# Graph attention layer with eight heads over a 6144-node adjacency matrix

A Trainium2 kernel in raw Bass, and a series of changes to it. Each change is traced through the code, then its result is given.

The kernel computes eight-head graph attention: `project_and_scan` projects `x` into `table` and scans adjacency rows into neighbour lists, `plan` places those lists, and `attend_edges` gathers and sums over the listed edges. In `attend_edges` the vector loop runs unit by unit through `score_edges`, `weigh`, `normalise` and `finish`, while the PE does `look_up`, `fold` and `sum_rows`. For the late tiles, `fold` packs adjacency words into PSUM, `top` keeps 24 keys, the largest eight of each of three column ranges, and `pick` decodes them into neighbour numbers. `count_late` compares listed degrees with adjacency sums and sets flags; `dense_attention` is a full masked softmax over all columns. Engines are ordered by hand-counted semaphores such as `folded`, `topped`, `picked`, `sides_done` and `weights`.

## The inputs

The reference program's inputs, by name, type and shape:

~~~text
x: float32 [6144, 512]
adj: int32 [6144, 6144]
L0_gnn_W: float32 [8, 512, 64]
L0_gnn_a1: float32 [8, 64]
L0_gnn_a2: float32 [8, 64]
~~~

## The kernel

This version passes the check below. Parts that the changes do not touch are left out, as marked.

~~~python
import concourse.bass as bass
from concourse import mybir
from contextlib import ExitStack
F32 = mybir.dt.float32
BF16 = mybir.dt.bfloat16
I32 = mybir.dt.int32
ALU = mybir.AluOpType
ACT = mybir.ActivationFunctionType
AX = mybir.AxisListType
P = 128
N = 6144
D = 512
H = 8
F = 64
HF = H * F
TILES = N // P
KC = D // P
TABLE = HF + H
EPS = 1e-5
ALPHA = 0.2
NEG_BIG = -9e15
FLAG_SPREAD = 60.0
STEP = 1 << 14
INFO = 2 + 2 * H
GROUP = 1024
GROUPS = N // GROUP
XB = 6
EARLY = 30
HALF = N // 2
COPY_TILES, COPY_ROWS = 2, 8
COPIED = tuple(range(0, 22, COPY_TILES)) + (46,)
PACK = 4
FP8 = mybir.dt.float8e4
PAIRS = 4
WORDS = HALF // (2 * PAIRS)
UNIT = 1472
LIFT = UNIT * 2 * sum(8 ** k for k in range(PAIRS))
KEYS = 24
CHOICES = KEYS * 2 * PAIRS
LATE = TILES - EARLY
PICK_STEPS = 8
# ... lines 42 to 80 left out
VISITS = make_visits()
V = len(VISITS)
SLOTS = {"A": 40, "B": 24, "C": 16}
COUNT = {"A": 8, "B": 12, "C": 36}
FIRST = {"A": 0, "B": 8, "C": 20}
SEGMENTS = max(len(v.segments) for v in VISITS)
LAYOUTS = {1: even_shares(16), 2: even_shares(8), 12: even_shares(4)}
DIRECT = max(v.direct for v in VISITS)
WIDEST = 10
EARLY_VISITS = next(k for k, v in enumerate(VISITS) if v.tile >= EARLY)
EARLY_KINDS = (("A", 0, 8), ("B", 8, 20), ("C", 20, EARLY_VISITS))
# ... lines 92 to 113 left out
UNITS = make_units()
U = len(UNITS)
GROUPED = [u for u in UNITS if u.last]
BLOCKS = max(u.blocks for u in UNITS)
RESTS = max(u.rests for u in UNITS)
# ... lines 119 to 215 left out
def by_byte(array, first, segments):
    return array[:, 8 * PACK * first:8 * PACK * (first + segments)].rearrange("p (b w) -> p b w", b=PACK)
# ... lines 218 to 264 left out
def setup(nc, sb, x, adj, W, a1, a2):
    with ExitStack() as ctx:
        a_rows = ctx.enter_context(nc.sbuf_tensor("a_rows", [P, 2, H, F], F32))
        product = ctx.enter_context(nc.sbuf_tensor("product", [P, 2, 2, H, F], F32))
        w_loaded, a_loaded, ones_set = (ctx.enter_context(nc.semaphore(n)) for n in ("w_loaded", "a_loaded", "ones_set"))
        product_done, folded = (ctx.enter_context(nc.semaphore(n)) for n in ("product_done", "folded"))
        block = ctx.enter_context(nc.Block())
        @block.sync
        def _(sp):
            sp.dma_start(sb["x_rows"][:, 0], x[0:P]).then_inc(sb["x_loaded"][0], 16)
            sp.dma_start(a_rows[:, 0], broadcast_rows(a1)).then_inc(a_loaded, 16)
            sp.dma_start(a_rows[:, 1], broadcast_rows(a2)).then_inc(a_loaded, 16)
            for kc in range(KC):
                sp.dma_start(sb["W"][:, kc, :].rearrange("p (h f) -> p h f", h=H),
                             W[:, kc * P:(kc + 1) * P, :].rearrange("h p f -> p h f")).then_inc(w_loaded, 16)
            for u in range(1, 3):
                sp.dma_start(sb["x_rows"][:, u], x[u * P:(u + 1) * P]).then_inc(sb["x_loaded"][u], 16)
            load_adj(sp, sb, adj, 0)
            load_adj(sp, sb, adj, 1)
            for u in range(3, XB):
                sp.dma_start(sb["x_rows"][:, u], x[u * P:(u + 1) * P]).then_inc(sb["x_loaded"][u], 16)
            for i in range(2, 6):
                load_adj(sp, sb, adj, i)
        @block.gpsimd
        def _(pool):
            nc.gpsimd.memset(sb["ones"][:], 1.0).then_inc(ones_set, 1)
            pool.wait_ge(ones_set, 1)
            nc.gpsimd.affine_select(out=sb["ident"][:], in_=sb["ones"][:], compare_op=ALU.is_equal, fill=0.0,
                                    base=0, pattern=[[-1, P]], channel_multiplier=1)
            nc.gpsimd.iota(sb["digits"][:], [[1, N]], base=1, channel_multiplier=0, allow_small_or_imprecise_dtypes=True)
            for t, segments in LAYOUTS.items():
                for _, first, count in shares_of(t):
                    for b in range(PACK):
                        for s in range(count):
                            nc.gpsimd.memset(by_byte(sb["bases"][t], first, count)[:, b, 8 * s:8 * s + 8], float(1 + b + segments[first + s][0]))
            nc.gpsimd.memset(sb["eight"][:], 8.0)
            nc.gpsimd.memset(sb["below_one"][:], -0.5)
        @block.vector
        def _(dve):
            def fold(kc):
                dve.wait_ge(product_done, kc + 1)
                nc.vector.tensor_reduce(sb["Wa"][:, kc, :], product[:, kc % 2].rearrange("p a h f -> p (a h) f"),
                                        AX.X, ALU.add).then_inc(folded, 1)
            dve.wait_ge(a_loaded, 32)
            for kc in range(KC):
                dve.wait_ge(w_loaded, 16 * KC)
                if kc >= 2:
                    dve.wait_ge(folded, kc - 1)
                nc.vector.tensor_tensor(product[:, kc % 2], sb["W"][:, kc, :].rearrange("p (h f) -> p h f", h=H)
                                        .unsqueeze(1).to_broadcast([P, 2, H, F]), a_rows[:], ALU.mult).then_inc(product_done, 1)
                if kc >= 1:
                    fold(kc - 1)
            fold(KC - 1)
def count_early(nc, dve, sb, crowd_done, shares, filled, counted):
    E, n = EARLY_VISITS, [0]
    used = {kind: sb["used" + kind] for kind, _, _ in EARLY_KINDS}
    degree, listed, empty, rising, in_slots, in_rows = (sb[name] for name in ("degree", "listed", "empty", "rising_col", "in_slots", "in_rows"))
    def did(ins):
        n[0] += 1
        ins.then_inc(counted, 1)
    def settle():
        dve.wait_ge(counted, n[0])
    dve.wait_ge(crowd_done, shares)
    dve.wait_ge(sb["cut_step"], cut_count(EARLY))
    dve.wait_ge(sb["checked"], 2 * EARLY)
    for kind, v0, v1 in EARLY_KINDS:
        did(nc.vector.tensor_scalar(used[kind][:], sb["info" + kind][:, 0:v1 - v0, 0:SLOTS[kind]], 0.0, None, ALU.is_gt))
# ... lines 332 to 353 left out
def project_and_scan(nc, sb, x, adj, table, out):
    x_rows, x_loaded = sb["x_rows"], sb["x_loaded"]
    HB = 3
# ... lines 357 to 369 left out
    with ExitStack() as ctx:
        def buf(name, shape, dtype=F32):
            return ctx.enter_context(nc.sbuf_tensor(name, shape, dtype))
        def psum(name, shape):
            return ctx.enter_context(nc.psum_tensor(name, shape, F32))
        def sem(name):
            return ctx.enter_context(nc.semaphore(name))
# ... lines 377 to 394 left out
        def _(sp):
            for t in range(TILES):
                if t >= 1:
                    sp.wait_ge(h_copied, t)
                    sp.dma_start(table[(t - 1) * P + 1:t * P + 1], h_rows[:, (t - 1) % HB]).then_inc(stored[(t - 1) % HB], 16)
                if t + XB < TILES:
                    sp.wait_ge(norm_done, t + 1)
                    sp.dma_start(x_rows[:, t % XB], x[(t + XB) * P:(t + XB + 1) * P]).then_inc(x_loaded[t % XB], 16)
                for i in range(6, 2 * EARLY + 3):
                    if act_round[occupant(i)] == t:
                        load_adj(sp, sb, adj, i)
                if t % 2 == 0 and 1 <= t // 2 <= len(COPIED):
                    copy_nodes(sp, sb, x, out, COPIED[t // 2 - 1])
            sp.wait_ge(h_copied, TILES)
            sp.dma_start(table[(TILES - 1) * P + 1:N + 1], h_rows[:, (TILES - 1) % HB]).then_inc(stored[(TILES - 1) % HB], 16)
            for u in range(HB):
                sp.wait_ge(stored[u], 16 * (TILES // HB))
# ... lines 412 to 521 left out
        def _(pe):
            def turn(t):
                if t < TILES:
                    pe.wait_ge(norm_done, t + 1)
                    if t >= 2:
                        pe.wait_ge(normedT_done, t - 1)
                    for kc in range(KC):
                        mm = nc.tensor.transpose(psT[:, t % 2, kc], normed[:, t % 2, kc * P:(kc + 1) * P], sb["ident"][:])
                    mm.then_inc(transposed, 1)
            def project(t):
                pe.wait_ge(normedT_done, t + 1)
                if t >= 2:
                    pe.wait_ge(h_copied, t - 1)
                for kc in range(KC):
                    nc.tensor.matmul(psH[:, t % 2], normedT[:, t % 2, kc], sb["W"][:, kc], start=(kc == 0), stop=(kc == KC - 1))
                    mm = nc.tensor.matmul(psS[:, t % 2, 0:2 * H], normedT[:, t % 2, kc], sb["Wa"][:, kc],
                                          start=(kc == 0), stop=(kc == KC - 1))
                mm.then_inc(projected, 1)
            turn(0)
            for t in range(TILES):
                turn(t + 1)
                project(t)
        @block.gpsimd
        def _(pool):
# ... lines 546 to 555 left out
            def spread(t):
# ... lines 557 to 562 left out
                nc.gpsimd.tensor_tensor(gap[:, t, 1:2], gap[:, t, 0:1], gap[:, t, 0:1], ALU.mult).then_inc(moment_step, 1)
                pool.wait_ge(moment_step, 4 * t + 3)
                nc.gpsimd.tensor_tensor(gap[:, t, 2:3], gap[:, t, 1:2], weight_of_gap[:], ALU.mult).then_inc(moment_step, 1)
                pool.wait_ge(moment_step, 4 * t + 4)
                nc.gpsimd.tensor_tensor(squares[:, t:t + 1], both[:, t, 2:3], gap[:, t, 2:3], ALU.add).then_inc(squares_done, 1)
            def offset(t):
                if t >= TILES:
                    return
                pool.wait_ge(rstd_done, t + 1)
                nc.gpsimd.tensor_tensor(scaled[:, t:t + 1], both[:, t, 1:2], rstd[:, t:t + 1], ALU.mult).then_inc(scaled_done, 1)
                pool.wait_ge(scaled_done, t + 1)
                nc.gpsimd.tensor_tensor(shift[:, t:t + 1], scaled[:, t:t + 1], minus_half[:], ALU.mult).then_inc(shift_done, 1)
            def add_up(t):
                pool.wait_ge(h_copied, t + 1)
                if t >= 1:
                    pool.wait_ge(added, t)
                nc.gpsimd.tensor_tensor(sb["node_sum"][:], sb["node_sum"][:], h_rows[:, t % HB, 0:HF], ALU.add).then_inc(added, 1)
            for t in range(3):
# ... lines 581 to 589 left out
def plan(nc, sb, table):
    E, kinds = EARLY_VISITS, EARLY_KINDS
    with ExitStack() as ctx:
        def buf(name, shape, dtype=F32):
            return ctx.enter_context(nc.sbuf_tensor(name, shape, dtype))
        def sem(name):
            return ctx.enter_context(nc.semaphore(name))
# ... lines 597 to 601 left out
        psA = ctx.enter_context(nc.psum_tensor("psA", [P, 512], F32))
        psB = ctx.enter_context(nc.psum_tensor("psB", [P, 512], F32))
        psC = ctx.enter_context(nc.psum_tensor("psC2", [P, 512], F32))
        psD = ctx.enter_context(nc.psum_tensor("psD2", [P, 512], F32))
# ... lines 606 to 609 left out
        @block.gpsimd
        def _(pool):
            nc.gpsimd.memset(mean_row[:, 1], 0.0)
            nc.gpsimd.affine_select(out=sb["earlier"][:], in_=sb["ones"][:], compare_op=ALU.is_gt, fill=0.0,
                                    base=0, pattern=[[1, P]], channel_multiplier=-1).then_inc(made, 1)
            nc.gpsimd.iota(sb["row_no"][:], [[0, 1]], base=1, channel_multiplier=1, allow_small_or_imprecise_dtypes=True).then_inc(made, 1)
            nc.gpsimd.memset(sb["two_ones"], 1.0)
            nc.gpsimd.iota(sb["word_no"], [[WORDS // 2, 2], [0, WORDS // 2]], base=0, channel_multiplier=0,
                           allow_small_or_imprecise_dtypes=True).then_inc(made, 1)
            pool.wait_ge(made, 3)
            nc.gpsimd.iota(sb["word_no"][0:1], [[0, 2], [1, WORDS // 2]], base=0, channel_multiplier=0, allow_small_or_imprecise_dtypes=True)
            for half, first, count in ((0, 0, KEYS * 2 // 3), (1, KEYS * 2 // 3, KEYS // 3)):
                nc.gpsimd.iota(sb["origin"][:, first:first + count], [[0, count], [2 * WORDS, PAIRS], [1, 2]],
                               base=HALF * half + 1 + 2 * LIFT, channel_multiplier=0, allow_small_or_imprecise_dtypes=True)
            for k in range(PAIRS):
                nc.gpsimd.memset(sb["masks"][:, k, 0:1], 1 << 3 * k)
                nc.gpsimd.memset(sb["masks"][:, k, 1:2], 6 << 3 * k)
        @block.scalar
        def _(act):
            for k in range(PAIRS):
                nc.scalar.activation(sb["digit"][:, k], sb["ident"][:], ACT.Copy, scale=float(2 ** (25 + 3 * k)))
        @block.vector
        def _(dve):
            n = [0]
            def did(ins):
                n[0] += 1
                ins.then_inc(step, 1)
            def settle():
                dve.wait_ge(step, n[0])
# ... lines 639 to 662 left out
            did(nc.vector.scalar_tensor_tensor(bound[:].rearrange("p t h -> p (t h)"), raw[:].rearrange("p t h -> p (t h)"), ALPHA,
                                               raw[:].rearrange("p t h -> p (t h)"), ALU.mult, ALU.max))
            dve.wait_ge(made, 2)
            settle()
            for kind, v0, v1 in kinds:
# ... lines 668 to 694 left out
        def _(pe):
            pe.wait_ge(made, 1)
            nc.tensor.matmul(psA[:, 0:E], sb["earlier"][:], listed[:], start=True, stop=True)
            nc.tensor.matmul(psB[:, 0:E], sb["ones"][:], listed[:], start=True, stop=True).then_inc(summed, 1)
            pe.wait_ge(most_ready, 1)
            nc.tensor.transpose(psC[0:H, 0:P], most[:, 0:H], sb["ident"][:])
            nc.tensor.transpose(psC[0:H, P:2 * P], most[:, H:2 * H], sb["ident"][:]).then_inc(summed, 1)
            pe.wait_ge(extremes_ready, 1)
            nc.tensor.matmul(psD[:, 0:2 * H], sb["ones"][0:H, :], ext[:], start=True, stop=True).then_inc(summed, 1)
            nc.tensor.matmul(psC[:, 0:HF], sb["ones"][:], sb["node_sum"][:], start=True, stop=True).then_inc(summed, 1)
        @block.sync
        def _(sp):
            sp.wait_ge(mean_ready, 1)
            sp.dma_start(table[N + 1:N + 2], mean_row[:, 0]).then_inc(stored, 16)
            sp.dma_start(table[0:1], mean_row[:, 1]).then_inc(stored, 16)
            sp.wait_ge(stored, 32)
def attend_edges(nc, sb, x, adj, table, out):
    AHEAD, TURNS, RING, LOW = 3, 4, 36, HF // 2
    late = next(u for u, w in enumerate(UNITS) if w.tile >= EARLY)
    COUNTED = LATE
    assert COUNTED <= late - 6
    act_round = [(i - 1) // 2 for i in range(2 * LATE)]
    E = next(k for k, v in enumerate(VISITS) if v.tile >= EARLY)
# ... lines 718 to 728 left out
    with ExitStack() as ctx:
        def buf(name, shape, dtype=F32):
            return ctx.enter_context(nc.sbuf_tensor(name, shape, dtype))
        def psum(name, shape):
            return ctx.enter_context(nc.psum_tensor(name, shape, F32))
        def sem(name):
            return ctx.enter_context(nc.semaphore(name))
# ... lines 736 to 745 left out
        score = buf("score", [P, 3, BLOCKS, H])
        recip, agg = buf("recip", [P, 2, H]), buf("agg", [P, 2, 2, HF])
        result = buf("result", [P, 4, 2, HF])
        used, degree, half, listed, empty = (buf(n, [P, LV] + more) for n, more in (
            ("late_used", [SLOTS["C"]]), ("late_degree", []), ("late_half", []), ("late_listed", []), ("late_empty", [])))
        rising, late_sums, worst, flag_f = buf("late_rising", [P, LV, DIRECT]), buf("late_sums", [P, LV]), buf("worst", [P, 1]), buf("flag_f", [1, 1])
        psC, psP = psum("psC", [P, 512]), psum("psP", [P, 2, 3, 512])
        psW = psum("psW", [P, 64, H])
        keys, code, word = buf("word_keys", [P, 2, KEYS]), buf("code", [P, KEYS], I32), buf("word", [P, KEYS])
        places, hits = buf("word_columns", [P, KEYS, 2 * PAIRS]), buf("hits", [P, KEYS, 2 * PAIRS], I32)
        gathered = [sem(f"gathered{u}") for u in range(AHEAD)]
        x_added, stored, laid = ([sem(f"{n}{u}") for u in range(4)] for n in ("x_added", "out_stored", "out_added"))
        made = sem("counted")
        squared, owners, looked_up, facts_done = sem("squared"), sem("owners"), sem("looked_up"), sem("facts_done")
        sides_done = sem("sides_done")
# ... lines 761 to 774 left out
        def landed(u):
            return 16 * sum(w.blocks for w in UNITS[u % AHEAD:u + 1:AHEAD])
        def looked(array, w, more=INFO):
            width = w.slots + more
            return array[:, 0:w.rests * width].rearrange("p (q c) -> p q c", c=width)
# ... lines 780 to 788 left out
        @block.gpsimd
        def _(pool):
            nc.gpsimd.iota(edge_no[:], [[1, longest * P]], base=0, channel_multiplier=0, allow_small_or_imprecise_dtypes=True).then_inc(made, 1)
            nc.gpsimd.iota(list_no[:], [[P, longest]], base=0, channel_multiplier=1, allow_small_or_imprecise_dtypes=True).then_inc(made, 1)
            nc.gpsimd.memset(rising[:], 0.0).then_inc(late_cleared, 1)
            def add_x(g):
                w, o = GROUPED[g], g % 4
                pool.wait_ge(bent, g + 1)
                if lies_in_output(w):
                    if g == 0:
                        pool.wait_ge(sb["copied"], 16 * len(COPIED))
                    nc.gpsimd.dma_start(ot[:, w.tile:w.tile + w.tiles], result[:, o, 0:w.tiles], accum_op=ALU.add).then_inc(laid[o], 16)
                else:
                    nc.gpsimd.dma_start(result[:, o, 0:w.tiles], xt[:, w.tile:w.tile + w.tiles], accum_op=ALU.add).then_inc(x_added[o], 16)
            for u, w in enumerate(UNITS):
                k = u % AHEAD
                if u >= AHEAD:
                    pool.wait_ge(shifted, u - AHEAD + 1)
                if node_old[u] >= 0:
                    pool.wait_ge(summed, node_old[u] + 1)
# ... lines 809 to 825 left out
        def _(sp):
            for u in range(U):
                for i in range(2 * EARLY + 3, 2 * TILES):
                    if max(0, act_round[i - 3 - 2 * EARLY]) == u:
                        load_adj(sp, sb, adj, i)
            for k in range(4):
                sp.wait_ge(stored[k], 16 * sum(not lies_in_output(w) for w in GROUPED[k::4]))
                sp.wait_ge(laid[k], 16 * sum(lies_in_output(w) for w in GROUPED[k::4]))
# ... lines 834 to 899 left out
        def _(dve):
            dve.wait_ge(made, 2)
            def own(u):
                if u >= U:
                    return
                w = UNITS[u]
                for i, v in enumerate(w.parts):
                    span = slice(i * w.rest * P, (i + 1) * w.rest * P)
                    dve.wait_ge(squared, owned[u] + i + 1)
                    nc.vector.tensor_scalar(owner[:, u % 2, span], owner[:, u % 2, span], sb["half_sq"][:, v:v + 1],
                                            None, ALU.is_lt).then_inc(owners, 1)
            def front(u):
# ... lines 912 to 929 left out
                with nc.allow_low_precision(reason="whole numbers, of which one at most is not zero"):
                    nc.vector.tensor_reduce(column[:, u % AHEAD, 0:q], pick, AX.X, ALU.add).then_inc(columns, 1)
            def turn(u):
                if u >= U:
                    return
                w = UNITS[u]
                q, s = w.rests, w.slots
                if u >= TURNS:
                    dve.wait_ge(summed, u - TURNS + 1)
                dve.wait_ge(facts_done, u + 1)
                nc.vector.tensor_tensor(to_row[:, u % TURNS, 0:q], edge_no[:, 1:P + 1].unsqueeze(1).to_broadcast([P, q, P]),
                                        looked(facts[:, u % AHEAD], w, 2)[:, :, s + 1:s + 2].to_broadcast([P, q, P]),
                                        ALU.is_equal).then_inc(turned, 1)
            def score_edges(u):
                w = UNITS[u]
                k, b, n0 = u % AHEAD, w.blocks, node_at[u]
                dve.wait_ge(gathered[k], landed(u))
                dve.wait_ge(sides_done, u + 1)
                nc.vector.tensor_tensor(score[:, 0, 0:b], nodes[:, n0:n0 + b, HF:TABLE], sides[:, k, 0:b, 0:H], ALU.add).then_inc(added_s, 1)
                dve.wait_ge(added_s, u + 1)
                nc.vector.scalar_tensor_tensor(score[:, 1, 0:b], score[:, 0, 0:b], ALPHA, score[:, 0, 0:b],
                                               ALU.mult, ALU.max).then_inc(leaky, 1)
                dve.wait_ge(leaky, u + 1)
                if u >= 1:
                    dve.wait_ge(weights_kept, u)
                nc.vector.tensor_tensor(score[:, 2, 0:b], score[:, 1, 0:b], sides[:, k, 0:b, H:2 * H], ALU.subtract).then_inc(shifted, 1)
            def weigh(u):
                w = UNITS[u]
                n0 = node_at[u]
                dve.wait_ge(weights, u + 1)
                for lo, hi in ((0, w.directs), (w.directs, w.blocks)):
                    rows = by_head(nodes[:, n0 + lo:n0 + hi, 0:HF])
                    nc.vector.tensor_tensor(rows, rows, psW[:, lo:hi].unsqueeze(3).to_broadcast([P, hi - lo, H, F]),
                                            ALU.mult).then_inc(weighted, 1)
            def normalise(g):
                w, u = group_of(g)
                o = g % 2
                dve.wait_ge(summed, u + 1)
                nc.vector.reciprocal(recip[:, 0:w.tiles], psP[:, o, 1:1 + w.tiles, LOW:TABLE - LOW]).then_inc(recips, 1)
                dve.wait_ge(recips, g + 1)
                if g >= 2:
                    dve.wait_ge(bent, g - 1)
                for k, sums in enumerate((psP[:, o, 0, 0:w.tiles * LOW].rearrange("p (a d) -> p a d", a=w.tiles), psP[:, o, 1:1 + w.tiles, 0:LOW])):
                    ins = nc.vector.tensor_tensor(by_half(agg[:, o, 0:w.tiles, k * LOW:(k + 1) * LOW]), by_half(sums),
                                                  recip[:, 0:w.tiles, k * H // 2:(k + 1) * H // 2].unsqueeze(3)
                                                  .to_broadcast([P, w.tiles, H // 2, F]), ALU.mult)
                ins.then_inc(agg_done, 1)
            def finish(g):
                w, o = GROUPED[g], g % 4
                dve.wait_ge(grown_done, g + 1)
                nc.vector.scalar_tensor_tensor(result[:, o, 0:w.tiles], result[:, o, 0:w.tiles], -1.0, agg[:, g % 2, 0:w.tiles],
                                               ALU.add, ALU.max).then_inc(bent, 1)
            def top(n, half):
                dve.wait_ge(folded, 2 * n + half + 1)
                if half:
                    ins = nc.vector.max(keys[:, n % 2, 16:24], psC[:, 0:WORDS])
                else:
                    nc.vector.max(keys[:, n % 2, 0:8], psC[:, 0:WORDS // 2])
                    ins = nc.vector.max(keys[:, n % 2, 8:16], psC[:, WORDS // 2:WORDS])
                ins.then_inc(topped, 1)
            def pick(n):
                step = PICK_STEPS * n
                found = sb["cands"][:, 0, 0:CHOICES]
                best = sb["infoC"][:, E0 + n, 0:SLOTS["C"]]
                by_word = [P, KEYS, 2 * PAIRS]
                dve.wait_ge(topped, 2 * n + 2)
                nc.vector.tensor_scalar(code[:], keys[:, n % 2], float(LIFT + 100), 1.0 / UNIT, ALU.add, ALU.mult).then_inc(picked, 1)
                dve.wait_ge(picked, step + 1)
                nc.vector.scalar_tensor_tensor(word[:], code[:], -float(UNIT), keys[:, n % 2], ALU.mult, ALU.add).then_inc(picked, 1)
                nc.vector.tensor_tensor(hits[:], code[:].unsqueeze(2).to_broadcast(by_word),
                                        sb["masks"][:].rearrange("p k b -> p (k b)").unsqueeze(1).to_broadcast(by_word),
                                        ALU.bitwise_and).then_inc(picked, 1)
                dve.wait_ge(picked, step + 2)
                nc.vector.scalar_tensor_tensor(places[:], word[:].unsqueeze(2).to_broadcast(by_word), 2.0, sb["origin"],
                                               ALU.mult, ALU.add).then_inc(picked, 1)
                dve.wait_ge(picked, step + 4)
                nc.vector.scalar_tensor_tensor(found, hits[:].rearrange("p w c -> p (w c)"), 0.0, places[:].rearrange("p w c -> p (w c)"),
                                               ALU.is_gt, ALU.mult).then_inc(picked, 1)
                dve.wait_ge(picked, step + 5)
                nc.vector.max(best[:, 0:8], found).then_inc(picked, 1)
                dve.wait_ge(picked, step + 6)
                nc.vector.match_replace(found, best[:, 0:8], found, 0.0).then_inc(picked, 1)
                dve.wait_ge(picked, step + 7)
                nc.vector.max(best[:, 8:16], found).then_inc(picked, 1)
            steps = [0]
            def did(ins):
                steps[0] += 1
                ins.then_inc(late_step, 1)
            def settle():
                dve.wait_ge(late_step, steps[0])
            def count_late():
                info, s, flags = sb["infoC"], SLOTS["C"], sb["flags"]
                dve.wait_ge(picked, PICK_STEPS * LATE)
                dve.wait_ge(sb["checked"], 2 * TILES)
                dve.wait_ge(late_cleared, 1)
                did(nc.vector.tensor_scalar(used[:], info[:, E0:E0 + LV, 0:s], 0.0, None, ALU.is_gt))
                for v0, v1 in runs(E, V, lambda v: v.direct):
                    d = VISITS[v0].direct
                    did(nc.vector.tensor_copy(rising[:, v0 - E:v1 - E, 0:d], info[:, v0 - FIRST["C"]:v1 - FIRST["C"], 0:d]))
                settle()
                did(nc.vector.tensor_reduce(degree[:], used[:], AX.X, ALU.add))
                did(nc.vector.tensor_reduce(late_sums[:], sb["sums"][:, EARLY:TILES], AX.X, ALU.add))
                settle()
                did(nc.vector.tensor_scalar(late_sums[:], late_sums[:], float(N), None, ALU.add))
                did(nc.vector.tensor_tensor(listed[:], degree[:], sb["taken"][:, E:V], ALU.subtract))
                did(nc.vector.tensor_scalar(empty[:], degree[:], 0.0, None, ALU.is_equal))
                settle()
                nc.vector.tensor_scalar(listed[:], listed[:], 0.0, None, ALU.max).then_inc(late_counted, 1)
                did(nc.vector.scalar_tensor_tensor(rising[:, :, 0:1], empty[:].unsqueeze(2), float(N + 1), rising[:, :, 0:1],
                                                   ALU.mult, ALU.add))
                did(nc.vector.scalar_tensor_tensor(flags[:, EARLY:TILES], degree[:], 2.0, late_sums[:],
                                                   ALU.mult, ALU.not_equal))
                dve.wait_ge(late_counted, 1)
                did(nc.vector.tensor_scalar(half[:], listed[:], 0.5, None, ALU.mult))
                settle()
                did(nc.vector.tensor_copy(sb["column"][:, E:V], rising[:]))
                did(nc.vector.tensor_tensor(sb["half_sq"][:, E:V], half[:], half[:], ALU.mult))
            def place_late():
# ... lines 1048 to 1057 left out
                nc.vector.tensor_scalar(sb["neg_centre"][:, E:V], sb["neg_centre"][:, E:V], -1.0, 0.5,
                                        ALU.mult, ALU.add).then_inc(late_planned, 1)
                nc.vector.tensor_reduce(worst[:], flags[:], AX.X, ALU.max).then_inc(worst_ready, 1)
            own(0)
            own(1)
            front(0)
            turn(0)
            own(2)
            front(1)
            turn(1)
            for u in range(U):
                front(u + 2)
                score_edges(u)
                if 1 <= u <= LATE:
                    top(u - 1, 1)
                own(u + 3)
                if u >= 2 and UNITS[u - 2].last:
                    finish(UNITS[u - 2].group)
                weigh(u)
                if u < LATE:
                    top(u, 0)
                turn(u + 2)
                if 1 <= u <= LATE:
                    pick(u - 1)
                if u >= 1 and UNITS[u - 1].last:
                    normalise(UNITS[u - 1].group)
                if u == COUNTED:
                    count_late()
                if u == COUNTED + 1:
                    place_late()
            finish(UNITS[U - 2].group)
            normalise(UNITS[U - 1].group)
            finish(UNITS[U - 1].group)
            dve.wait_ge(worst_summed, 1)
            nc.vector.tensor_scalar(flag_f[:], psC[0:1, 0:1], 0.0, None, ALU.is_gt).then_inc(late_step, 1)
            dve.wait_ge(late_step, steps[0] + 1)
            nc.vector.tensor_copy(sb["flag"][:], flag_f[:]).then_inc(late_step, 1)
        @block.tensor
        def _(pe):
            def look_up(u):
                if u >= U:
                    return
                w = UNITS[u]
                pe.wait_ge(owners, owned[u + 1])
                if u >= 1:
                    pe.wait_ge(sides_done, u)
                if 4 <= u < 4 + LATE:
                    pe.wait_ge(topped, 2 * (u - 4) + 2)
                if u > COUNTED + 3:
                    pe.wait_ge(late_planned, 1)
                rows = looked(psC, w)
                for i, v in enumerate(w.parts):
                    for q in range(i * w.rest, (i + 1) * w.rest):
                        mm = nc.tensor.matmul(rows[:, q], owner[:, u % 2, q * P:(q + 1) * P], sb["info" + w.kind][:, VISITS[v].place],
                                              start=True, stop=True)
                mm.then_inc(looked_up, 1)
            def sum_rows(u):
                w, o, n0 = UNITS[u], UNITS[u].group % 2, node_at[u]
                if w.first and w.group >= 2:
                    pe.wait_ge(agg_done, w.group - 1)
                for i in range(w.n):
                    to, opens, ends = (0, w.first and i == 0, w.last and i == w.n - 1) if w.tiles < w.n else (i, w.first, w.last)
# ... lines 1120 to 1128 left out
                    for j in range(w.rest):
                        r, z = i * w.rest + j, ends and j == w.rest - 1
                        n = n0 + w.directs + r
                        nc.tensor.matmul(low, to_row[:, u % TURNS, r], nodes[:, n, 0:LOW], start=False, stop=z)
                        mm = nc.tensor.matmul(high, to_row[:, u % TURNS, r], nodes[:, n, LOW:TABLE], start=False, stop=z)
                mm.then_inc(summed, 1)
            def fold(n, half):
                i = 2 * n + half
                pe.wait_ge(sb["checked"], 2 * EARLY + i + 1)
                if half:
                    pe.wait_ge(topped, i)
                else:
                    pe.wait_ge(sides_done, n + 4)
                pairs = sb["packed"][:, n % 2, half * HALF // PACK:(half + 1) * HALF // PACK].bitcast(BF16)
                nc.tensor.matmul(psC[:, 0:WORDS], sb["two_ones"], sb["word_no"], start=True, stop=False)
                for k in range(PAIRS):
                    mm = nc.tensor.matmul(psC[:, 0:WORDS], sb["digit"][:, k], pairs[:, k * WORDS:(k + 1) * WORDS],
                                          start=False, stop=(k == PAIRS - 1))
                mm.then_inc(folded, 1)
            look_up(0)
            look_up(1)
            look_up(2)
            for u in range(U):
# ... lines 1152 to 1157 left out
                if u == COUNTED:
                    pe.wait_ge(late_counted, 1)
                    pe.wait_ge(sides_done, u + 4)
                    nc.tensor.matmul(psC[:, 0:LV], sb["earlier"][:], listed[:], start=True, stop=True)
                    nc.tensor.matmul(psC[:, LV:2 * LV], sb["ones"][:], listed[:], start=True, stop=True).then_inc(late_placed, 1)
            pe.wait_ge(worst_ready, 1)
            pe.wait_ge(sides_done, U)
            nc.tensor.matmul(psC[0:1, 0:1], worst[:], sb["ones"][:, 0:1], start=True, stop=True).then_inc(worst_summed, 1)
def lay_out_s2(nc, sb, s2_rows):
    BATCH = 4
    with ExitStack() as ctx:
        s2T = ctx.enter_context(nc.sbuf_tensor([H, N], F32))
        ps = ctx.enter_context(nc.psum_tensor([P, 2, 512], F32))
        transposed = ctx.enter_context(nc.semaphore())
        copied = ctx.enter_context(nc.semaphore())
        copied_odd = ctx.enter_context(nc.semaphore("copied_odd"))
        stored = ctx.enter_context(nc.semaphore())
        stored_too = ctx.enter_context(nc.semaphore("stored_too"))
        block = ctx.enter_context(nc.Block())
        @block.tensor
        def _(pe):
            for b in range(TILES // BATCH):
                if b >= 2:
                    pe.wait_ge(copied_odd if b % 2 else copied, b // 2)
                for j in range(BATCH):
                    mm = nc.tensor.transpose(ps[0:H, b % 2, j * P:(j + 1) * P], S2(sb)[:, b * BATCH + j], sb["ident"][:])
                mm.then_inc(transposed, 1)
        @block.vector
        def _(dve):
            for b in range(0, TILES // BATCH, 2):
                dve.wait_ge(transposed, b + 1)
                nc.vector.tensor_copy(s2T[:, b * 512:(b + 1) * 512], ps[0:H, 0]).then_inc(copied, 1)
        @block.scalar
        def _(act):
            for b in range(1, TILES // BATCH, 2):
                act.wait_ge(transposed, b + 1)
                nc.scalar.activation(s2T[:, b * 512:(b + 1) * 512], ps[0:H, 1], ACT.Copy).then_inc(copied_odd, 1)
        @block.sync
        def _(sp):
            sp.wait_ge(copied, TILES // BATCH // 2)
            sp.wait_ge(copied_odd, TILES // BATCH // 2)
            sp.dma_start(s2_rows[0:H // 2], s2T[0:H // 2]).then_inc(stored, 16)
            sp.wait_ge(stored, 16)
        @block.gpsimd
        def _(pool):
            pool.wait_ge(copied, TILES // BATCH // 2)
            pool.wait_ge(copied_odd, TILES // BATCH // 2)
            pool.dma_start(s2_rows[H // 2:H], s2T[H // 2:H]).then_inc(stored_too, 16)
            pool.wait_ge(stored_too, 16)
def dense_attention(nc, sb, x, adj, table, s2_rows, out):
    PAIR = 2
    PAIRS = H // PAIR
    BANKS = N // 512
    with ExitStack() as ctx:
        s2b = ctx.enter_context(nc.sbuf_tensor([P, PAIR, N], F32))
        h_pair = ctx.enter_context(nc.sbuf_tensor([P, TILES, PAIR * F], F32))
        adj_rows = ctx.enter_context(nc.sbuf_tensor([P, N], I32))
        barred = ctx.enter_context(nc.sbuf_tensor([P, N], F32))
        probs = ctx.enter_context(nc.sbuf_tensor([P, PAIR, N], F32))
        small = ctx.enter_context(nc.sbuf_tensor([P, PAIR, 4], F32))
        rowmax = ctx.enter_context(nc.sbuf_tensor([P, PAIR], F32))
        rowsum = ctx.enter_context(nc.sbuf_tensor([P, PAIR], F32))
        recip = ctx.enter_context(nc.sbuf_tensor([P, PAIR], F32))
        probsT = ctx.enter_context(nc.sbuf_tensor([P, 2, 512], F32))
        x_part = ctx.enter_context(nc.sbuf_tensor([P, PAIR * F], F32))
        fin = ctx.enter_context(nc.sbuf_tensor([P, 4, PAIR * F], F32))
        psT = ctx.enter_context(nc.psum_tensor([P, 2, 512], F32))
        psO = ctx.enter_context(nc.psum_tensor([P, 2, 512], F32))
        sem = lambda name: ctx.enter_context(nc.semaphore(name))
# ... lines 1227 to 1236 left out
        def _(sp):
            sp.sem_inc(stored, 16)
            with sp.Fori(0, PAIRS) as g:
                sp.wait_ge(fin_done, g * TILES + 1)
                for u in range(PAIR):
                    sp.dma_start(s2b[:, u], broadcast_rows(s2_rows[bass.ds(g * PAIR + u, 1)][0])).then_inc(pair_loaded, 16)
                sp.dma_start(h_pair[:], table[1:N + 1].rearrange("(t p) d -> p t d", p=P)[:, :, bass.ds(g * PAIR * F, PAIR * F)]
                             ).then_inc(pair_loaded, 16)
                with sp.Fori(0, TILES) as t:
                    step = g * TILES + t
                    sp.wait_ge(barred_done, step + 1)
                    sp.dma_start(adj_rows[:], adjt[bass.ds(t, 1)][0]).then_inc(adj_loaded, 16)
                    sp.wait_ge(fin_done, step + 1)
                    sp.dma_start(x_part[:], x.rearrange("(t p) d -> t p d", p=P)[bass.ds(t, 1)][0][:, bass.ds(g * PAIR * F, PAIR * F)]
                                 ).then_inc(x_loaded, 16)
                    sp.wait_ge(fin_done, step + 2)
                    sp.dma_start(out.rearrange("(t p) d -> t p d", p=P)[bass.ds(t, 1)][0][:, bass.ds(g * PAIR * F, PAIR * F)],
                                 fin[:, 3]).then_inc(stored, 16)
            sp.wait_ge(stored, 16 * PAIRS * TILES + 16)
# ... lines 1256 to 1301 left out
        def _(act):
            with act.Fori(0, PAIRS) as g:
                with act.Fori(0, TILES) as t:
                    step = g * TILES + t
                    for u in range(PAIR):
                        act.wait_ge(max_done, 2 * step + u + 1)
                        nc.scalar.activation(probs[:, u], probs[:, u], ACT.Exp, bias=rowmax[:, u:u + 1],
                                             accum_out=rowsum[:, u:u + 1]).then_inc(probs_done, 1)
                    act.wait_ge(fin_neg, 2 * step + 2)
                    nc.scalar.activation(fin[:, 2], fin[:, 1], ACT.Exp).then_inc(fin_exp, 1)
# ... lines 1312 to 1343 left out
def build(nc, x, adj, W, a1, a2, out):
    table = nc.dram_tensor("table", (N + 2, TABLE), F32).ap()
    s2_rows = nc.dram_tensor("s2_rows", (H, N), F32).ap()
    with ExitStack() as ctx:
        def buf(name, shape, dtype=F32):
            return ctx.enter_context(nc.sbuf_tensor(name, shape, dtype))
# ... lines 1350 to 1352 left out
        with ExitStack() as edges:
            def tmp(name, shape, dtype=F32):
                sb[name] = edges.enter_context(nc.sbuf_tensor(name, shape, dtype))
# ... lines 1356 to 1384 left out
            for name in ("keyed", "best_found", "searched", "checked", "cands_ready", "cut_step", "rose"):
                sb[name] = edges.enter_context(nc.semaphore(name))
            sb["copied"] = edges.enter_context(nc.semaphore("nodes_copied"))
            sb["adj_loaded"] = [edges.enter_context(nc.semaphore(f"adj_loaded{u}")) for u in range(6)]
            with ExitStack() as scan:
                for name, shape, dtype in (("W", [P, KC, HF], F32), ("Wa", [P, KC, 2 * H], F32), ("x_rows", [P, XB, D], F32),
                                           ("digits", [P, N], F32), ("node_sum", [P, HF], F32), ("adj_rows3", [P, HALF], I32),
                                           ("adj_rows4", [P, HALF], I32), ("adj_rows5", [P, HALF], I32)):
                    sb[name] = scan.enter_context(nc.sbuf_tensor("sb_" + name, shape, dtype))
                sb["adj_rows"] = [sb[f"adj_rows{k}"] for k in range(6)]
                sb["x_loaded"] = [scan.enter_context(nc.semaphore(f"x_loaded{u}")) for u in range(XB)]
                for kind, v0, v1 in EARLY_KINDS:
                    sb["used" + kind] = scan.enter_context(nc.sbuf_tensor("used" + kind, [P, v1 - v0, SLOTS[kind]], F32))
                for name, shape in (("degree", [P, EARLY_VISITS]), ("listed", [P, EARLY_VISITS]), ("empty", [P, EARLY_VISITS]),
                                    ("rising_col", [P, EARLY_VISITS, DIRECT]), ("in_slots", [P, EARLY]), ("in_rows", [P, EARLY])):
                    sb[name] = scan.enter_context(nc.sbuf_tensor(name, shape, F32))
# ... lines 1401 to 1408 left out
_INS = ['x', 'adj', 'L0_gnn_W', 'L0_gnn_a1', 'L0_gnn_a2']
_OUTS = [((6144, 512), 'float32')]
def kernel(**inputs):
# ... lines 1412 to 1417 left out
    for name in _INS:
        a = _np.ascontiguousarray(inputs[name])
        arrays[f"in_{name}_dram"] = a
        args.append(nc.dram_tensor(f"in_{name}_dram", a.shape, _mybir.dt.from_np(a.dtype), kind="ExternalInput").ap())
    for i, (shape, dtype) in enumerate(_OUTS):
        dt = _mybir.dt.from_np(_np.dtype(dtype))
        args.append(nc.dram_tensor(f"out_{i}_dram", shape, dt, kind="ExternalOutput").ap())
# ... lines 1425 to 1429 left out
~~~

## The check

Each version is built for the chip and then run in the instruction-level simulator with its race detector on. The run must end, and the outputs must be finite and agree with the reference within bounds. A version can fail by a data race (a PSUM bank conflict among them), a semaphore race, a deadlock, NaN or inf, wrong values, a read of memory that it has not written, or a refusal by the build. The simulator fills memory that was never written with NaN and refuses most reads of bytes that still belong to an earlier tile.

## Change 1, to the kernel above

~~~diff
--- before.py
+++ after.py
@@ -751,7 +751,7 @@
         rising, late_sums, worst, flag_f = buf("late_rising", [P, LV, DIRECT]), buf("late_sums", [P, LV]), buf("worst", [P, 1]), buf("flag_f", [1, 1])
         psC, psP = psum("psC", [P, 512]), psum("psP", [P, 2, 3, 512])
         psW = psum("psW", [P, 64, H])
-        keys, code, word = buf("word_keys", [P, 2, KEYS]), buf("code", [P, KEYS], I32), buf("word", [P, KEYS])
+        keys, code, word = buf("word_keys", [P, KEYS]), buf("code", [P, KEYS], I32), buf("word", [P, KEYS])
         places, hits = buf("word_columns", [P, KEYS, 2 * PAIRS]), buf("hits", [P, KEYS, 2 * PAIRS], I32)
         gathered = [sem(f"gathered{u}") for u in range(AHEAD)]
         x_added, stored, laid = ([sem(f"{n}{u}") for u in range(4)] for n in ("x_added", "out_stored", "out_added"))
@@ -982,10 +982,10 @@
             def top(n, half):
                 dve.wait_ge(folded, 2 * n + half + 1)
                 if half:
-                    ins = nc.vector.max(keys[:, n % 2, 16:24], psC[:, 0:WORDS])
+                    ins = nc.vector.max(keys[:, 16:24], psC[:, 0:WORDS])
                 else:
-                    nc.vector.max(keys[:, n % 2, 0:8], psC[:, 0:WORDS // 2])
-                    ins = nc.vector.max(keys[:, n % 2, 8:16], psC[:, WORDS // 2:WORDS])
+                    nc.vector.max(keys[:, 0:8], psC[:, 0:WORDS // 2])
+                    ins = nc.vector.max(keys[:, 8:16], psC[:, WORDS // 2:WORDS])
                 ins.then_inc(topped, 1)
             def pick(n):
                 step = PICK_STEPS * n
@@ -993,9 +993,9 @@
                 best = sb["infoC"][:, E0 + n, 0:SLOTS["C"]]
                 by_word = [P, KEYS, 2 * PAIRS]
                 dve.wait_ge(topped, 2 * n + 2)
-                nc.vector.tensor_scalar(code[:], keys[:, n % 2], float(LIFT + 100), 1.0 / UNIT, ALU.add, ALU.mult).then_inc(picked, 1)
+                nc.vector.tensor_scalar(code[:], keys[:], float(LIFT + 100), 1.0 / UNIT, ALU.add, ALU.mult).then_inc(picked, 1)
                 dve.wait_ge(picked, step + 1)
-                nc.vector.scalar_tensor_tensor(word[:], code[:], -float(UNIT), keys[:, n % 2], ALU.mult, ALU.add).then_inc(picked, 1)
+                nc.vector.scalar_tensor_tensor(word[:], code[:], -float(UNIT), keys[:], ALU.mult, ALU.add).then_inc(picked, 1)
                 nc.vector.tensor_tensor(hits[:], code[:].unsqueeze(2).to_broadcast(by_word),
                                         sb["masks"][:].rearrange("p k b -> p (k b)").unsqueeze(1).to_broadcast(by_word),
                                         ALU.bitwise_and).then_inc(picked, 1)
@@ -1074,11 +1074,11 @@
                 if u >= 2 and UNITS[u - 2].last:
                     finish(UNITS[u - 2].group)
                 weigh(u)
-                if u < LATE:
-                    top(u, 0)
                 turn(u + 2)
                 if 1 <= u <= LATE:
                     pick(u - 1)
+                if u < LATE:
+                    top(u, 0)
                 if u >= 1 and UNITS[u - 1].last:
                     normalise(UNITS[u - 1].group)
                 if u == COUNTED:
~~~

The change keeps one copy of `keys` instead of two and moves `top(u, 0)` behind `turn(u + 2)` and `pick(u - 1)`. Two things are to be checked: whether every wait in `turn(u + 2)` and `pick(u - 1)` can be met before `top(u, 0)` raises `topped`, and whether `pick(u - 1)` has finished reading `keys` before `top(u, 0)` writes it.

In iteration u, `turn(u + 2)` asks for `summed` at u - 1 and `facts_done` at u + 3, and `pick(u - 1)` asks for `topped` at 2u. `top(u, 0)` raises `topped` to 2u + 1, which the PE awaits in `fold(u, 1)` through `pe.wait_ge(topped, i)`. That call stands behind `fold(u, 0)`, whose `pe.wait_ge(sides_done, n + 4)` already needs `look_up(u + 3)`, so the lookup of unit u + 2 is ahead of it. The sums of unit u - 2 use rows that `weigh(u - 2)` scaled two iterations earlier. Where that unit ends a group, `normalise` already awaits these sums in iteration u - 1, ahead of `top(u, 0)` in both versions, so in the PE's loop they cannot stand behind `fold(u, 1)`, or the version before would lock. Count 2u comes from `top(u - 1, 1)` in the same iteration. Every wait can be met.

In `pick`, `keys` is read by the instructions that write `code` and `word`. With `hits` and `places` they make four increments of `picked`, and `dve.wait_ge(picked, step + 4)` collects all four. `top(u, 0)` is issued only after that wait, so both reads are over. `pick(u - 1)` in turn waits for both halves of its own `top`, so it sees one row set.

Verdict: it passes the check.

Result: the version passed the check.

## Change 2, to the kernel above

~~~diff
--- before.py
+++ after.py
@@ -298,7 +298,6 @@
                         for s in range(count):
                             nc.gpsimd.memset(by_byte(sb["bases"][t], first, count)[:, b, 8 * s:8 * s + 8], float(1 + b + segments[first + s][0]))
             nc.gpsimd.memset(sb["eight"][:], 8.0)
-            nc.gpsimd.memset(sb["below_one"][:], -0.5)
         @block.vector
         def _(dve):
             def fold(kc):
@@ -613,21 +612,6 @@
             nc.gpsimd.affine_select(out=sb["earlier"][:], in_=sb["ones"][:], compare_op=ALU.is_gt, fill=0.0,
                                     base=0, pattern=[[1, P]], channel_multiplier=-1).then_inc(made, 1)
             nc.gpsimd.iota(sb["row_no"][:], [[0, 1]], base=1, channel_multiplier=1, allow_small_or_imprecise_dtypes=True).then_inc(made, 1)
-            nc.gpsimd.memset(sb["two_ones"], 1.0)
-            nc.gpsimd.iota(sb["word_no"], [[WORDS // 2, 2], [0, WORDS // 2]], base=0, channel_multiplier=0,
-                           allow_small_or_imprecise_dtypes=True).then_inc(made, 1)
-            pool.wait_ge(made, 3)
-            nc.gpsimd.iota(sb["word_no"][0:1], [[0, 2], [1, WORDS // 2]], base=0, channel_multiplier=0, allow_small_or_imprecise_dtypes=True)
-            for half, first, count in ((0, 0, KEYS * 2 // 3), (1, KEYS * 2 // 3, KEYS // 3)):
-                nc.gpsimd.iota(sb["origin"][:, first:first + count], [[0, count], [2 * WORDS, PAIRS], [1, 2]],
-                               base=HALF * half + 1 + 2 * LIFT, channel_multiplier=0, allow_small_or_imprecise_dtypes=True)
-            for k in range(PAIRS):
-                nc.gpsimd.memset(sb["masks"][:, k, 0:1], 1 << 3 * k)
-                nc.gpsimd.memset(sb["masks"][:, k, 1:2], 6 << 3 * k)
-        @block.scalar
-        def _(act):
-            for k in range(PAIRS):
-                nc.scalar.activation(sb["digit"][:, k], sb["ident"][:], ACT.Copy, scale=float(2 ** (25 + 3 * k)))
         @block.vector
         def _(dve):
             n = [0]
~~~

The change removes the instructions in `setup` and `plan` that fill `below_one`, `two_ones`, `word_no`, `origin`, `masks` and `digit`. Two things are to be checked: whether each of these buffers is written before every instruction that reads it, such as those in `fold` and `pick`, and whether every wait on `made` in `plan` can be met by the increments that remain.

The removed `nc.gpsimd.memset(sb["below_one"][:], -0.5)` is the line that stored this constant. Its reader is among the lines left out; a constant of -0.5 fits the edge check: `count_late` adds `float(N)` to `late_sums` and compares with `degree` times 2.0, so each edge counts +1 and each gap -1, a sign taken about one half. `count_late` waits for `sb["checked"]` at `2 * TILES`, so that check runs for the late tiles, in `attend_edges`. A check that takes its -0.5 from `below_one` now reads memory that was never written, and the simulator refuses the read.

`fold` also reads `two_ones`, `word_no` and `digit`, and `pick` reads `masks` and `origin`, all without their fills: a second fault. It is met later, because `fold(0, 0)` waits for `checked` at 61, and the 61st increment is made by the first check that reads `below_one`.

In `plan`, `made` keeps two increments, from the `affine_select` and the `row_no` iota. `pool.wait_ge(made, 3)` is gone with the third; `dve.wait_ge(made, 2)` and `pe.wait_ge(made, 1)` are met. The waits hold; the unwritten operand remains.

Verdict: it reads memory that it has not written, or goes out of bounds.

Result: the version read memory that it had not written, or went out of bounds.

~~~text
RuntimeError: Attempt to read data for sbuf tensor below_one (id: 27) accessed memory that's uninitialized
~~~

## Change 3, on top of change 1

~~~diff
--- before.py
+++ after.py
@@ -1000,7 +1000,7 @@
                                         sb["masks"][:].rearrange("p k b -> p (k b)").unsqueeze(1).to_broadcast(by_word),
                                         ALU.bitwise_and).then_inc(picked, 1)
                 dve.wait_ge(picked, step + 2)
-                nc.vector.scalar_tensor_tensor(places[:], word[:].unsqueeze(2).to_broadcast(by_word), 2.0, sb["origin"],
+                nc.vector.scalar_tensor_tensor(places[:], word[:].unsqueeze(2).to_broadcast(by_word), 2.0, sb["origin"][:],
                                                ALU.mult, ALU.add).then_inc(picked, 1)
                 dve.wait_ge(picked, step + 4)
                 nc.vector.scalar_tensor_tensor(found, hits[:].rearrange("p w c -> p (w c)"), 0.0, places[:].rearrange("p w c -> p (w c)"),
@@ -1068,9 +1068,9 @@
             for u in range(U):
                 front(u + 2)
                 score_edges(u)
+                own(u + 3)
                 if 1 <= u <= LATE:
                     top(u - 1, 1)
-                own(u + 3)
                 if u >= 2 and UNITS[u - 2].last:
                     finish(UNITS[u - 2].group)
                 weigh(u)
~~~

The change writes `[:]` after `sb["origin"]` in `pick` and moves `own(u + 3)` in front of `top(u - 1, 1)`. Two things are to be checked: whether the count of `squared` that `own(u + 3)` awaits can be reached before `top(u - 1, 1)` raises `topped`, and whether `sb["origin"][:]` is a legal operand of the shape `by_word`.

`own(u + 3)` waits for `squared`, the squares of unit u + 3. `top(u - 1, 1)` raises `topped` from 2u - 1 to 2u. Count 2u is awaited by `pick(u - 1)`, later in the vector loop, and by `look_up(u + 3)`, where `2 * (u - 4) + 2` gives 2u. That lookup also opens with `pe.wait_ge(owners, owned[u + 1])`, increments that `own(u + 3)` makes only after seeing the squares. The squares therefore cannot depend on that lookup or on PE work behind it, or the version it starts from would lock. The count is reachable without `top(u - 1, 1)`.

`own` stores into `owner` and `top` into `keys`, and the lookup's matmuls into `psC` still wait for `topped`, so they stay behind the read of `psC`.

The iotas fill `sb["origin"][:, first:first + count]` for 16 and then 8 keys, with `PAIRS` times 2 values each. That is [128, 24, 8], the shape `by_word`. A full slice keeps every dimension and element, so the operand is legal and matches the broadcast `word`.

Verdict: it passes the check.

Result: the version passed the check.
